# A change to a kernel

A Trainium2 kernel in raw Bass. Each change is traced through the code before it is run; then its result is given, and at the end why.

## The inputs

From the reference program:

~~~python
kernel_name = 'mk_gnn_preln_d2_gnn_r16_19786e'
_drawn_inputs = setup_inputs
def setup_inputs(seed: int=0):
    np.random.seed(seed)
    _w = jnp.asarray
    def _rec_inputs():
        import jax
        import jax.numpy as jnp
        _gk = jax.random.key(seed)
        x = -0.0001978 + 0.9998 * jax.random.normal(jax.random.fold_in(_gk, 1), (6250, 128), jnp.float32)
        _s = jax.random.randint(jax.random.fold_in(_gk, 2), (100000,), 0, 6250, jnp.int32)
        _d = jax.random.randint(jax.random.fold_in(_gk, 3), (100000,), 0, 6250, jnp.int32)
        _loop = jnp.arange(6250, dtype=jnp.int32)
        src = jnp.concatenate([_s, _d, _loop])
        dst = jnp.concatenate([_d, _s, _loop])
        _o = jnp.argsort(dst, stable=True)
        src = src[_o]
        dst = dst[_o]
        return (x, src, dst)
    x, src, dst = _rec_inputs()
    def _L0_gnn_setup():
        import jax, jax.numpy as jnp
        import numpy as np
        N_NODES = 3125
        N_EDGES = 50000
        D_MODEL = 128
        N_HEAD = 8
        key = jax.random.key(seed)
        k_e, k_x, k_q, k_k, k_v = jax.random.split(key, 5)
        bound = float(np.sqrt(6.0 / (D_MODEL + D_MODEL)))
        return {'edge_index': jax.random.randint(k_e, (2, N_EDGES), 0, N_NODES, dtype=jnp.int64), 'embeds': jax.random.normal(k_x, (N_NODES, D_MODEL), dtype=jnp.float32), 'Wq': jax.random.uniform(k_q, (D_MODEL, D_MODEL), jnp.float32, -bound, bound), 'Wk': jax.random.uniform(k_k, (D_MODEL, D_MODEL), jnp.float32, -bound, bound), 'Wv': jax.random.uniform(k_v, (D_MODEL, D_MODEL), jnp.float32, -bound, bound), 'gamma': jnp.ones((D_MODEL,), jnp.float32), 'beta': jnp.zeros((D_MODEL,), jnp.float32), 'n_head': N_HEAD}
    _L0_gnn_all = _L0_gnn_setup()
    _L0_gnn_in = {k: v for k, v in _L0_gnn_all.items() if k in ('Wq', 'Wk', 'Wv', 'gamma', 'beta')}
    del _L0_gnn_all
    def _L1_gnn_setup():
        import jax, jax.numpy as jnp
        import numpy as np
        N_NODES = 2500
        N_EDGES = 40000
        D_FEAT = 128
        key = jax.random.key(seed)
        k1, k2, k3, k4 = jax.random.split(key, 4)
        x = jax.random.normal(k1, (N_NODES, D_FEAT), dtype=jnp.float32)
        beta = jax.random.uniform(k2, (1,), dtype=jnp.float32)
        row = jax.random.randint(k3, (N_EDGES,), 0, N_NODES)
        col = (row + 1 + jax.random.randint(k4, (N_EDGES,), 0, N_NODES - 1)) % N_NODES
        edge_index = jnp.stack([row, col]).astype(jnp.int64)
        return {'x': x, 'beta': beta, 'edge_index': edge_index}
    _L1_gnn_all = _L1_gnn_setup()
    _L1_gnn_in = {k: v for k, v in _L1_gnn_all.items() if k in ('beta',)}
    del _L1_gnn_all
    return {'x': x, 'src': src, 'dst': dst, 'L0_gnn_Wq': _L0_gnn_in['Wq'], 'L0_gnn_Wk': _L0_gnn_in['Wk'], 'L0_gnn_Wv': _L0_gnn_in['Wv'], 'L0_gnn_gamma': _L0_gnn_in['gamma'], 'L0_gnn_beta': _L0_gnn_in['beta'], 'L1_gnn_beta': _L1_gnn_in['beta']}
def setup_inputs(seed=0):
    import zlib
    import numpy as np
    out = dict(_drawn_inputs(seed))
    spreads = {'L0_gnn_gamma': (1.0, 0.2), 'L0_gnn_beta': (0.0, 0.1)}
    factors = {}
    for name, (base, spread) in spreads.items():
        noise = np.random.default_rng([zlib.crc32(name.encode()), seed]).standard_normal(out[name].shape)
        drawn = base * np.exp(spread * noise) if base else spread * noise
        out[name] = jnp.asarray(drawn.astype(out[name].dtype))
    for name, factor in factors.items():
        out[name] = (out[name] * factor).astype(out[name].dtype)
    return out
~~~

## The kernel

This version passes the check below. Parts that the changes do not touch are left out, as marked.

~~~python
import concourse.bass as bass
from concourse import mybir
from contextlib import ExitStack
P = 128
N = 6250
D = 128
HEADS = 8
HD = D // HEADS
E = 206250
NBLK = (N + P - 1) // P
NPAD = NBLK * P
NBUK = NBLK + 1
TAIL = N - (NBLK - 1) * P
LASTB = NBLK - 1
STEP = 10
CHUNK = 90
SPC = CHUNK // STEP
SIGN_AT, STAGE_AT, ROWS_AT, ADDR_AT, HOT_AT, ROWI_AT = 1, 2, 5, 7, 3, 8
# ... lines 19 to 24 stand in the diff
CSTORE = 3
NCHUNK = 18
COLS = NCHUNK * CHUNK
LASTROW = E - (P - 1) * COLS
PAD_SRC = P * NBLK
BATCH = 10
BATCHES = CHUNK // BATCH
BRING = 3
GT = 4
GE = GT * P
ROW = 16
OWN = 1 << (P * CHUNK + NBUK * (ROW - 1) + ROW * P - 1).bit_length()
CG = (P * CHUNK + NBUK * (ROW - 1) + ROW * P - 1) // (ROW * P)
UPG = 4
UW = GE // UPG
UNITS = (E + NBLK * (ROW - 1 + UW - 1)) // UW
GROUPS = -(-UNITS // UPG)
# ... lines 42 to 45 left out
ROOM = CG * P * ROW
KEY, MARK, SRC_BIT = 16, 128, 1 << 30
KEYS, LOCS = (1 << 13) - 1, (1 << 8) - 1
RING0 = 8
RING1 = 12
NEAR = 4
# ... lines 52 to 58 stand in the diff
TRIO = 3
FOUR = 4
QUADS = -(-GROUPS // FOUR)
# ... lines 62 to 67 left out
PART = 7
PARTS = NBLK // PART
EARLY = 4
AW0 = D + HEADS
AW1 = D + 1
TW = D + 2
# ... lines 74 to 76 left out
i32 = mybir.dt.int32
ALU = mybir.AluOpType
ACT = mybir.ActivationFunctionType
AX_X = mybir.AxisListType.X
ds = bass.ds
def need(eng, semaphore, value):
    if isinstance(value, int) and value <= 0:
        return
    eng.wait_ge(semaphore, value)
# ... lines 86 to 94 left out
def under(ap, n):
    return ap.unsqueeze(1).broadcast_to((ap.shape[0], n, ap.shape[1]))
def sort_and_project(nc, mem, dram, ins):
    src, dst, x, wq, wk, wv, gamma, beta, cos_beta = ins
    with ExitStack() as ctx:
        def sb(name, shape, dt=f32):
            return ctx.enter_context(nc.sbuf_tensor(name, shape, dt))
        def sem(name):
            return ctx.enter_context(nc.semaphore(name))
        iota, ident, x_sb, q_sb, s_go = mem["iota"], mem["ident"], mem["x"], mem["q"], mem["go"]
        h_sb = mem["h"][:, 0:NBLK * D].rearrange("p (t f) -> p t f", f=D)
        slots, loc_f, blkid, gb_sb, cb_sb = mem["slots"], mem["loc"], mem["blkid"], mem["gb"], mem["cb"]
        PS = mem["psum"]
# ... lines 108 to 111 left out
        blk_b = sb("blk_b", [P, COLS], bf16)
        pk_f = sb("pk_f", [P, COLS])
        tri = sb("tri", [P, P])
        tri_b = sb("tri_b", [P, P], bf16)
        rest_b = sb("rest_b", [P, P], bf16)
        less_b = sb("less_b", [P, P], bf16)
        bidiag = sb("bidiag", [P, P])
        ones_b = sb("ones_b", [P, 1], bf16)
        ones_2 = sb("ones_2", [2, P], bf16)
# ... lines 121 to 124 left out
        stat = sb("stat", [P, 4, NBLK])
        row_no = mem["slot_words"][:, 0:CG * P].bitcast(f32)
        hot_words = mem["acc"][:, 0:3 * NBUK * CHUNK // 2].bitcast(bf16)
        hot = hot_words[:, 0:2 * NBUK * CHUNK].rearrange("p (r b c) -> p r b c", r=2, c=CHUNK)
        bucket_no = hot_words[:, 2 * NBUK * CHUNK:3 * NBUK * CHUNK].rearrange("p (b c) -> p b c", c=CHUNK)
# ... lines 130 to 143 left out
        cnt_row = part_room[0:1, :].rearrange("p (r k n) -> p r k n", r=2, k=CSTORE)
        to_part = part_room.bitcast(bf16)[:, 0:BRING * P * BATCH].rearrange("p (k n c) -> p k n c", k=BRING, c=BATCH)
        cnt = sb("cnt", [NBUK, NCHUNK * STEP])
        off = sb("off", [NBUK, NCHUNK * STEP])
        off_i = sb("off_i", [NBUK, 2, NCHUNK * STEP], i32)
        off_parts = sb("off_parts", [NBUK, 2, NCHUNK * STEP], bf16)
        offrow = sb("offrow", [2, 2, NBUK * STEP], bf16)
        addr = sb("addr", [P, 2, CG], i32)
        stage = sb("stage", [P, 2, CG * ROW])
        bk = sb("bk", [NBUK, 4])
        bk_i = sb("bk_i", [NBUK, 2], i32)
        n_i = sb("n_i", [NBUK, 2, NCHUNK], i32)
        edges = sb("edges", [NBUK, NCHUNK])
        rows = sb("rows", [NBUK, NCHUNK])
        before = sb("before", [NBUK, NCHUNK])
        first = sb("first", [NBUK, NCHUNK])
        edge = sb("edge", [NBUK, NCHUNK])
        delta = sb("delta", [NBUK, NCHUNK])
        step_d = sb("step_d", [NBUK, NCHUNK])
        step_i = sb("step_i", [NBUK, 2, NCHUNK], i32)
        step_b = sb("step_b", [NBUK, NCHUNK, 3], bf16)
        row_f = sb("row_f", [P, CG])
        gid = sb("gid", [1, UPG, GROUPS])
        h_now = sb("h_now", [P, 2, QT, D])
        hT = sb("hT", [P, QT * P])
        kv = sb("kv", [P, 2, QT, 2 * D])
        cnt_ps = [PS[0:1, 512 * k:512 * k + NBUK * STEP] for k in range(4)]
        place_ps = [PS[:, 512 * k:512 * k + 2 * CG * ROW] for k in range(2)]
        rank_ps = PS[:, 1024:1024 + NBUK * STEP]
        row_ps = PS[:, 1536:1536 + 3 * CG]
        base_ps = PS[0:NBUK, 2048:2049]
        first_ps = PS[0:NBUK, 2050:2050 + NCHUNK]
        step_ps = PS[0:NBUK, 2080:2080 + NCHUNK]
        gid_ps = PS[0:1, 2048:2048 + 512 * UPG].rearrange("p (k n) -> p k n", k=UPG)[:, :, 0:GROUPS]
        hT_ps = PS[:, 2048:2048 + QT * P]
        qkv_ps = [PS[:, 2560 + 512 * k:2560 + 512 * k + 3 * D] for k in range(QT)]
        qkv_all = PS[:, 2560:2560 + 512 * QT].rearrange("p (k f) -> p k f", f=512)
        s_const = sem("s_const")
        s_pool = sem("s_pool")
        s_pads = sem("s_pads")
        s_src, s_dst, s_x, s_w, s_gb = (sem(n) for n in ("s_src", "s_dst", "s_x", "s_w", "s_gb"))
        s_filler = sem("s_filler")
        s_filled = sem("s_filled")
        s_prep = sem("s_prep")
        s_hot = sem("s_hot")
# ... lines 189 to 195 stand in the diff
        s_pknow = sem("s_pknow")
        s_equal = sem("s_equal")
        s_gcount = sem("s_gcount")
        s_base = sem("s_base")
# ... lines 200 to 203 left out
        s_gid = sem("s_gid")
        s_gidread = sem("s_gidread")
        s_offc = sem("s_offc")
        s_offd = sem("s_offd")
        s_row = [sem("s_row0"), sem("s_row1")]
        s_rank = sem("s_rank")
        s_ranked = sem("s_ranked")
# ... lines 211 to 219 left out
        s_scat = [sem("s_scat0"), sem("s_scat1")]
        s_mean = sem("s_mean")
        s_sq = sem("s_sq")
        s_var = sem("s_var")
        s_std = sem("s_std")
        s_scale = sem("s_scale")
# ... lines 226 to 254 left out
        def load_ends(eng, tile, edges, done):
            for a, b in ((0, 96), (96, 112), (112, P - 1)):
                if a == 96:
                    eng.wait_ge(s_pads, 2)
                eng.dma_start(tile[a:b, :], edges[a * COLS:b * COLS].rearrange("(p c) -> p c", c=COLS)).then_inc(done, 16)
            eng.dma_start(tile[P - 1:P, 0:LASTROW],
                          edges[(P - 1) * COLS:E].rearrange("(p c) -> p c", p=1)).then_inc(done, 16)
        @block.sync
        def _(sp):
            load_ends(sp, src_i, src, s_src)
            sp.wait_ge(s_filler, 2)
            sp.dma_start(words_in(dram, 0, WHOLE), filler[:, 0:WHOLE, :]).then_inc(s_filled, 16)
            sp.dma_start(last_words(dram), filler[0:REST, WHOLE, :]).then_inc(s_filled, 16)
            for k, w in enumerate((wq, wk, wv)):
                sp.dma_start(w_sb[:, k * D:(k + 1) * D], w).then_inc(s_w, 16)
            for k, w in enumerate((gamma, beta)):
                sp.dma_start(gb_sb[:, k, :], w.rearrange("(o f) -> o f", o=1).broadcast_to((P, D))).then_inc(s_gb, 16)
# ... lines 272 to 290 stand in the diff
                    if tiles:
                        s, first_tile, n = tiles
                        sp.wait_ge(s_hnow, s + 1)
                        sp.dma_start(h_sb[:, ds(first_tile, n), :], h_now[:, half, 0:n, :]).then_inc(s_hd[half], 16)
# ... lines 295 to 301 left out
            def loads(t, r):
                if not (isinstance(t, int) and t == NCHUNK // 2 - 1):
                    sp.wait_ge(s_rank, SPC * (2 * t + r) + 1)
                    sp.dma_start(offrow[:, r:r + 1, :], dram["offs"][:, ds(2 * t + r + 2, 1), :]).then_inc(s_row[r], 16)
# ... lines 306 to 310 left out
            sp.wait_ge(s_gb, 48)
            sp.wait_ge(s_filled, 32)
        @block.gpsimd
        def _(pool):
# ... lines 315 to 349 left out
            def scatters(t, r, part):
# ... lines 351 to 356 left out
                for g in range(per * part, per * (part + 1)):
                    pool.indirect_dma_start(
                        out=words_of, out_offset=bass.IndirectOffsetOnAxis(ap=addr[:, r, g:g + 1], axis=0),
                        in_=stage[:, r, g * ROW:(g + 1) * ROW], in_offset=None).then_inc(s_scat[r], 16)
            def chunk(t, r):
                ch = 2 * t + r
                for n, b in enumerate(POOLED_AT):
# ... lines 364 to 366 left out
                    nc.gpsimd.tensor_tensor(to_place[:, k, :, :].rearrange("p c n -> p n c"), is_place[:, k, :, :],
                                            under(pk_now[:, r, BATCH * b:BATCH * (b + 1)], CG * ROW),
                                            ALU.mult).then_inc(s_pooled, 1)
                    if b in SCATTER_AT and r == 1:
                        scatters(t, 0, SCATTER_AT.index(b))
                    elif b in SCATTER_AT and not (isinstance(t, int) and t == 0):
                        scatters(t - 1, 1, SCATTER_AT.index(b))
            every_chunk(pool, chunk)
            for part in range(len(SCATTER_AT)):
                scatters(NCHUNK // 2 - 1, 1, part)
            for r in range(2):
# ... lines 378 to 385 stand in the diff
                need(pe, s_cntrow, ch - 3)
                for m in range(SPC):
# ... lines 388 to 396 stand in the diff
            pe.wait_ge(s_stepb, 1)
            for k in range(UPG):
# ... lines 399 to 418 stand in the diff
                pe.wait_ge(s_stepb, 1)
                need(pe, s_rowsread, ch)
                for g in range(CG):
                    last = nc.tensor.matmul(row_ps[:, 3 * g:3 * g + 3], start[0:NBUK, g * P:(g + 1) * P],
                                            step_b[:, ds(ch, 1), :].rearrange("p o k -> p (o k)"),
                                            start=True, stop=True)
                last.then_inc(s_rows, 1)
            def project(tiles, half, turn):
                s, first_tile, n = tiles
                if turn:
                    pe.wait_ge(s_gidread, 1)
# ... lines 430 to 434 left out
                else:
                    pe.wait_ge(s_hTc, s + 1)
                    pe.wait_ge(s_gidread, 1)
# ... lines 438 to 442 left out
            def chunk(t, r):
                ch, following, next_but_one = 2 * t + r, after(t, r, 1), after(t, r, 2)
                need(pe, s_stage, ch - 1)
                for b in range(BATCHES):
# ... lines 447 to 456 left out
                    if b in POOLED_AT:
                        pe.wait_ge(s_pooled, len(POOLED_AT) * ch + POOLED_AT.index(b) + 1)
# ... lines 459 to 461 left out
                        last = nc.tensor.matmul(place_ps[r], to_part[:, k, :, c], pieces[:, k, c, :],
                                                start=(b == 0 and c == 0), stop=(b == BATCHES - 1 and c == BATCH - 1))
# ... lines 464 to 470 stand in the diff
                rank(0, 1, m)
            pe.wait_ge(s_w, 48)
            every_chunk(pe, chunk)
# ... lines 474 to 479 stand in the diff
            act.dma_start(x_sb[0:TAIL, LASTB, :], x[LASTB * P:N, :]).then_inc(s_x, 16)
            def squares(a, b):
                act.wait_ge(s_mean, len(MEANS_AT))
                for t in range(a, min(b, NBLK)):
                    nc.scalar.activation(q_sb[:, t, :], x_sb[:, t, :], ACT.Square, bias=stat[:, 0, t:t + 1],
# ... lines 485 to 491 stand in the diff
                    per = -(-NBLK // (NCHUNK - SQUARES_AT))
                    squares(per * (ch - SQUARES_AT), per * (ch - SQUARES_AT + 1))
            act.wait_ge(s_var, 1)
            nc.scalar.activation(stat[:, 2, :], stat[:, 1, :], ACT.Sqrt).then_inc(s_std, 1)
            act.wait_ge(s_scale, 1)
            act.wait_ge(s_gid, 1)
            act.wait_ge(s_packed, 1)
            act.wait_ge(s_edge, 1)
            act.wait_ge(s_const, 10)
            def sign_of(t, r):
                nc.scalar.activation(pk_now[:, r, :], pk_f[:, ds(CHUNK * (2 * t + r), CHUNK)],
                                     ACT.Copy).then_inc(s_pknow, 1)
                nc.scalar.activation(start[0:NBUK, 0:CG * P], row_no[0:NBUK, :], ACT.Sign,
                                     bias=edge[:, ds(2 * t + r, 1)]).then_inc(s_sign, 1)
# ... lines 506 to 558 left out
        def _(dve):
            nc.vector.memset(src_i[96:P, LASTROW:COLS], PAD_SRC).then_inc(s_pads, 1)
            nc.vector.memset(dst_i[96:P, LASTROW:COLS], 0).then_inc(s_pads, 1)
            nc.vector.memset(x_sb[:, LASTB, :], 0.0).then_inc(s_pads, 1)
            nc.vector.memset(ones_b[:, :], 1.0).then_inc(s_prep, 1)
            nc.vector.memset(ones_2[:, :], 1.0).then_inc(s_prep, 1)
            tt, ts, stt = nc.vector.tensor_tensor, nc.vector.tensor_scalar, nc.vector.scalar_tensor_tensor
            lsr = ALU.logical_shift_right
            link = Chain(dve, mem["links"])
            scratch = pk_f[:, :].bitcast(i32)
# ... lines 569 to 588 stand in the diff
            link(ts(place_no[:, :, :], over(iota[:, :], BATCH), float(OWN // P), None, ALU.add))
            dve.wait_ge(s_dst, 64)
# ... lines 591 to 621 stand in the diff
            link(stt(step_d[:, :].unsqueeze(2), first[:, :].unsqueeze(2), float(ROW), off_k[:, :, 0:1],
                     ALU.mult, ALU.subtract))
            link(tt(off_i[:, 0, :].rearrange(by_chunk, c=STEP), off_k, over(step_d[:, :], STEP), ALU.add))
# ... lines 625 to 630 stand in the diff
            stt(delta[:, :], delta[:, :], keep[0:NBUK, :], room[0:NBUK, :], ALU.mult, ALU.add).then_inc(s_delta, 1)
            ts(ge[0:NBLK, :], iota_g[0:NBLK, :], bk[0:NBLK, 2:3], None, ALU.is_ge).then_inc(s_ge, 1)
            link(nc.vector.tensor_copy(mem["unit0"][:, :], bk[0:NBLK, 2:3]))
            dve.wait_ge(s_step, 1)
            link(nc.vector.tensor_copy(step_i[:, 0, :], step_ps))
            for k, shifts in enumerate((16, 8, 0)):
                if k < 2:
                    asr = ALU.arith_shift_right
                    link(ts(step_i[:, 1, :], step_i[:, 0, :], shifts, None, asr))
                    link(ts(step_i[:, 1, :], step_i[:, 1, :], shifts, None, ALU.logical_shift_left))
                    link(nc.vector.tensor_copy(step_b[:, :, k:k + 1], step_i[:, 1, :].unsqueeze(2)))
# ... lines 642 to 647 stand in the diff
                one_hot(r, CHUNK * (2 * t + r)).then_inc(s_hot, 1)
            def pick(t, r, m):
                q = SPC * (2 * t + r) + m
                dve.wait_ge(s_rank, q + 1)
                need(dve, s_split, 6 * (2 * t + r - 1) + 1)
                nc.vector.reduce_max(pos_f[:, m * STEP:(m + 1) * STEP], rank_ps.rearrange("p (b c) -> p c b", c=STEP),
                                     AX_X).then_inc(s_ranked, 1)
            def row_numbers(t, r):
                dve.wait_ge(s_rows, 2 * t + r + 1)
                need(dve, s_addr, 2 * t + r)
                nc.vector.reduce_sum(row_f[:, :], row_ps.rearrange("p (g k) -> p g k", k=3), AX_X).then_inc(s_rowsread, 1)
            def split(t, r):
                ch = 2 * t + r
                n = 6 * ch
                dve.wait_ge(s_ranked, SPC * (ch + 1))
                nc.vector.tensor_copy(pos[:, :], pos_f[:, :]).then_inc(s_split, 1)
                dve.wait_ge(s_split, n + 1)
                ts(pos_r[:, :], pos[:, :], ROW.bit_length() - 1, P - 1, lsr, ALU.bitwise_and).then_inc(s_split, 1)
                ts(pos_g[:, :], pos[:, :], (ROW * P).bit_length() - 1, ROW.bit_length() - 1,
                   lsr, ALU.logical_shift_left).then_inc(s_split, 1)
                ts(pos_s[:, :], pos[:, :], ROW - 1, None, ALU.bitwise_and).then_inc(s_split, 1)
                dve.wait_ge(s_split, n + 4)
                tt(place_b[:, r, :], pos_g[:, :], pos_s[:, :], ALU.add).then_inc(s_split, 1)
                ts(part_of[:, r, :], pos_r[:, :], float(OWN // P), None, ALU.add).then_inc(s_split, 1)
# ... lines 672 to 676 left out
            def chunk(t, r):
                ch, following, next_but_one = 2 * t + r, after(t, r, 1), after(t, r, 2)
                dve.wait_ge(s_split, 6 * ch + 6)
                for b in range(BATCHES):
                    k, q, col = b % BRING, BATCHES * ch + b, BATCH * b
                    dve.wait_ge(s_used, q + 1)
                    tt(is_place[:, k, :, :], under(place_b[:, r, col:col + BATCH], CG * ROW),
                       place_no[:, 0:CG * ROW, :], ALU.is_equal).then_inc(s_equal, 1)
                    if following:
                        pick(*following, b)
                    tt(to_part[:, k, :, :], under(part_of[:, r, col:col + BATCH], P),
                       place_no[:, :, :], ALU.is_equal).then_inc(s_topart, 1)
# ... lines 689 to 694 left out
                    for half in range(2):
                        tiles = tiles_of(t, r, half)
                        if tiles and b == PROJECT_AT[half] + 2:
                            s, first_tile, n = tiles
                            dve.wait_ge(s_qkv, s + 1)
                            nc.vector.tensor_copy(q_sb[:, ds(first_tile, n), :],
# ... lines 701 to 720 stand in the diff
        step(i, i % ring, i // ring)
    with eng.Fori(peel, whole) as t:
        for u in range(ring):
# ... lines 724 to 728 left out
class BlockNumbers:
    def __init__(self, nc, eng, blkid, ring, span, ahead):
        self.nc, self.eng, self.blkid = nc, eng, blkid
        self.ring, self.span, self.ahead = ring, span, ahead
        self.turn, self.part, self.first, self.held = None, None, None, ()
    def __call__(self, i, u, t, h):
        part = u // self.span
# ... lines 736 to 781 left out
def hand_names(dram):
    per, step = P // GT, HAND1 * GT // (P // 4)
    rows = dram["names"].rearrange("k a c -> (k a) c")
    return rows[2 * step - 1:step * (HANDS1 + 1):step, :].rearrange("(o n) c -> o n c", o=1)
def layer0_edges(nc, mem, dram):
    with ExitStack() as ctx:
        def sb(name, shape, dt=f32):
            return ctx.enter_context(nc.sbuf_tensor(name, shape, dt))
        def sem(name):
            return ctx.enter_context(nc.semaphore(name))
        iota, ident, q_sb, s_go = mem["iota"], mem["ident"], mem["q"], mem["go"]
        slots, loc_f, blkid, acc = mem["slots"], mem["loc"], mem["blkid"], mem["acc"]
        acc = acc[:, 0:NBLK * AW0]
        part_no = mem["part_no"]
        PS = mem["psum"]
        G = sb("kv_rows", [P, RING0, GT, 2 * D])
        idx = sb("idx_ring", [P, RING0, GT], i32)
        hot = sb("hot0", [P, NEAR, GE])
        hotT = sb("hotT0", [P, NEAR, GE])
        own = sb("own0", [P, RING0, GE], u8)
        rows = sb("rows0", [FOUR, RING0 // FOUR, GE], bf16)
# ... lines 803 to 807 left out
        vx = sb("vx0", [P, NEAR, GT, AW0])
        Q_ps = [PS[:, 512 * k:512 * k + GE] for k in range(NEAR)]
        B_ps = [PS[:, 512 * k:512 * k + GE] for k in (4, 5)]
        S_ps = [PS[:, 512 * k:512 * k + HALF * AW0].rearrange("p (h f) -> p h f", h=HALF) for k in (6, 7)]
        tile_ps = PS[:, 0:SLABS * P].rearrange("p (k e) -> p k e", e=P)
        word_ps = PS[:, 2048:2048 + SLABS * P].rearrange("p (k e) -> p k e", e=P)
        words = hot.rearrange("p r e -> p (r e)")[:, 0:SLABS * P].rearrange("p (k c) -> p k c", c=P)
        s_ids = sem("s_ids0")
# ... lines 816 to 821 stand in the diff
        s_turned = sem("s_turned0")
        s_bytile = sem("s_bytile0")
        s_stored = sem("s_stored0")
        s_row = [sem(f"s_row0_{k}") for k in range(RING0 // FOUR)]
        s_pick = sem("s_pick")
        s_spread = sem("s_spread0")
        s_hot = sem("s_hot0")
# ... lines 829 to 885 left out
        def _(act):
# ... lines 887 to 895 left out
            act.wait_ge(s_decoded, 1)
# ... lines 897 to 914 left out
        def _(pe):
            for n, (a, b) in enumerate(LOADS):
                pe.wait_ge(s_words[n], 32 if b == SLABS else 16)
                for k in range(a, b):
# ... lines 919 to 925 stand in the diff
            last.then_inc(s_turned, 1)
            pe.wait_ge(s_bytile, 2)
            pe.wait_ge(s_pick, 1)
            block_3_on = BlockNumbers(nc, pe, blkid, RING0, IDS0, 3)
            def step(i, u, t):
# ... lines 931 to 944 left out
                if inside(i - 3):
                    k = (u - 3) % NEAR
                    pe.wait_ge(s_vx, i - 2)
                    pe.wait_ge(s_hot, i - 2)
# ... lines 949 to 956 left out
        def _(dve):
            nc.vector.tensor_copy(pick_row[:, :, :], over(ident[0:FOUR, 0:FOUR], P)).then_inc(s_pick, 1)
            link = Chain(dve, mem["links"])
            flat_ps = word_ps.rearrange("p k e -> p (k e)").bitcast(i32)
# ... lines 961 to 972 stand in the diff
            def add_unit(i, u, t, h):
                g = i - 4
# ... lines 975 to 977 left out
                need(dve, s_acc, UPG * g + h)
                sums = acc[:, ds(blk * AW0, AW0)]
                nc.vector.tensor_tensor(sums, sums, S_ps[h // HALF][:, h % HALF, :], ALU.add).then_inc(s_acc, 1)
            def step(i, u, t):
                if inside(i + 4):
# ... lines 983 to 987 left out
                    nc.vector.tensor_scalar(hotT[:, k, :], B_ps[u % 2], part_no[:, 0:1], None,
                                            ALU.is_equal).then_inc(s_hotT, 1)
# ... lines 990 to 1026 left out
def between_layers(nc, mem, dram):
    with ExitStack() as ctx:
        def sb(name, shape, dt=f32):
            return ctx.enter_context(nc.sbuf_tensor(name, shape, dt))
        def sem(name):
            return ctx.enter_context(nc.semaphore(name))
        x_sb, q_sb, gb, cb = mem["x"], mem["q"], mem["gb"], mem["cb"]
        h_sb = mem["h"][:, 0:NBLK * D].rearrange("p (t f) -> p t f", f=D)
        acc = mem["acc"][:, 0:NBLK * AW0].rearrange("p (t f) -> p t f", f=AW0)
# ... lines 1036 to 1045 left out
        s_sq = sem("s_sq1")
        s_var = sem("s_var1")
        s_std = sem("s_std1")
# ... lines 1049 to 1057 left out
        def _(sp):
            rows = dram["h1"].rearrange("(t p) f -> p t f", p=P)
# ... lines 1060 to 1099 left out
        def _(dve):
            link = Chain(dve, mem["links"])
            tt, ts = nc.vector.tensor_tensor, nc.vector.tensor_scalar
            heads = "p t (h d) -> p t h d"
            def mean_of(src, a, b):
                link(nc.vector.reduce_sum(mean[:, a:b], src[:, a:b, :], AX_X))
                ts(nmean[:, a:b], mean[:, a:b], -1.0 / D, None, ALU.mult).then_inc(s_mean, 1)
            def scale_of(n, eps):
                dve.wait_ge(s_sq, PARTS * n)
                dve.wait_ge(s_mean, PARTS * n)
                ts(var[:, :], var[:, :], 1.0 / D, eps, ALU.mult, ALU.add).then_inc(s_var, 1)
                dve.wait_ge(s_std, n)
                link(nc.vector.reciprocal(rstd[:, :], std[:, :]))
                tt(shift[:, :], nmean[:, :], rstd[:, :], ALU.mult).then_inc(s_rstd, 1)
            link(ts(rden[:, :, :], acc[:, :, D:AW0], 1e-8, None, ALU.add))
            link(nc.vector.reciprocal(rden[:, :, :], rden[:, :, :]))
            for c in range(PARTS):
                a, b = PART * c, PART * (c + 1)
                link(tt(q_sb[:, a:b, :].rearrange(heads, d=HD), acc[:, a:b, 0:D].rearrange(heads, d=HD),
                        rden[:, a:b, :].unsqueeze(3).broadcast_to((P, PART, HEADS, HD)), ALU.mult))
                link(tt(q_sb[:, a:b, :], q_sb[:, a:b, :], h_sb[:, a:b, :], ALU.add))
                mean_of(q_sb, a, b)
            nc.vector.memset(table[:, :, D:D + 1], 1.0)
            scale_of(1, 1e-6)
            for c in range(PARTS):
# ... lines 1125 to 1130 stand in the diff
            def table_of(n):
                a, b = halves[n]
                dve.wait_ge(s_std, n + 3)
                link(ts(std[:, a:b], std[:, a:b], 1e-30, None, ALU.max))
                link(nc.vector.reciprocal(rstd[:, a:b], std[:, a:b]))
                nc.vector.tensor_copy(table[:, a:b, D + 1:TW], rstd[:, a:b].unsqueeze(2)).then_inc(s_tab, 1)
            for c in range(PARTS):
# ... lines 1138 to 1141 left out
                if c in (EARLY - 1, PARTS - 1):
                    last.then_inc(s_var, 1)
# ... lines 1144 to 1155 left out
def layer1_edges(nc, mem, dram):
    with ExitStack() as ctx:
        def sb(name, shape, dt=f32):
            return ctx.enter_context(nc.sbuf_tensor(name, shape, dt))
        def sem(name):
            return ctx.enter_context(nc.semaphore(name))
        iota, ident, q_sb, s_go = mem["iota"], mem["ident"], mem["q"], mem["go"]
        slots, loc_f, blkid, cb = mem["slots"], mem["loc"], mem["blkid"], mem["cb"]
        acc = mem["h"]
        hotT = mem["acc"][:, 0:RING1 * GE].rearrange("p (r e) -> p r e", e=GE)
        PS = mem["psum"]
# ... lines 1167 to 1173 left out
        hot = sb("hot1", [P, RING1, P, GT], bf16)
# ... lines 1175 to 1195 left out
        first_ps = [PS[:, 512 * k:512 * k + GROUPS] for k in range(UPG)]
# ... lines 1197 to 1204 left out
        s_hot = sem("s_hot1")
# ... lines 1206 to 1313 left out
        def _(pe):
# ... lines 1315 to 1317 left out
            for k in range(UPG):
                part = starts[:, GROUPS * k:GROUPS * (k + 1)]
# ... lines 1320 to 1363 left out
        def _(dve):
# ... lines 1365 to 1398 left out
            def step(i, u, t):
# ... lines 1400 to 1423 left out
                if inside(i - 4):
                    w, v = (u - 4) % RING1, (u - 4) % SOON
                    before = 0.0 if isinstance(i, int) and i == 4 else tops[:, (u - 5) % RING1, UPG - 1, 1:2]
# ... lines 1427 to 1446 left out
def finish(nc, mem, out):
    with ExitStack() as ctx:
# ... lines 1449 to 1451 left out
        x_sb, q_sb = mem["x"], mem["q"]
        acc = mem["h"][:, :].rearrange("p (t f) -> p t f", f=AW1)
# ... lines 1454 to 1456 left out
        def _(dve):
# ... lines 1458 to 1460 left out
            for a, b in ((0, half), (half, NBLK)):
                link(nc.vector.tensor_tensor(q_sb[:, a:b, :], acc[:, a:b, 0:D], over(den[:, a:b], D), ALU.mult))
                nc.vector.tensor_tensor(q_sb[:, a:b, :], q_sb[:, a:b, :], x_sb[:, a:b, :], ALU.add).then_inc(s_res, 1)
# ... lines 1464 to 1470 left out
            sp.dma_start(out[LASTB * P:N, :], q_sb[0:TAIL, LASTB, :]).then_inc(s_out, 16)
            sp.wait_ge(s_out, 48)
_INS = ["x", "src", "dst", "L0_gnn_Wq", "L0_gnn_Wk", "L0_gnn_Wv", "L0_gnn_gamma", "L0_gnn_beta", "L1_gnn_beta"]
# ... lines 1474 to 1480 stand in the diff
        "names": nc.dram_tensor("tile_names", (WHOLE, 4, P), i32).ap(),
        "kv": nc.dram_tensor("kv_table", (NPAD, 2 * D), f32).ap(),
        "h1": nc.dram_tensor("h1_table", (NPAD, TW), f32).ap(),
    }
    with ExitStack() as ctx:
        def sb(name, shape, dt=f32):
            return ctx.enter_context(nc.sbuf_tensor(name, shape, dt))
        mem = {
# ... lines 1489 to 1495 left out
            "blkid": sb("blkid", [1, UNITS], i32),
            "acc": sb("acc", [P, max(NBLK * AW0, 3 * CHUNK * NBUK // 2)]),
            "gb": sb("gb_sb", [P, 2, D]),
# ... lines 1499 to 1502 left out
            "psum": ctx.enter_context(nc.psum_tensor("psum", [P, 4096], f32)),
        }
        mem["go"] = ctx.enter_context(nc.semaphore("s_go"))
        mem["links"] = {"semaphore": ctx.enter_context(nc.semaphore("s_links")), "count": 0}
# ... lines 1507 to 1526 left out
~~~

## The check

Each version is built for the chip and then run in the instruction-level simulator with its race detector on. The run must end, and the outputs must be finite and agree with the reference within bounds. A version can fail by a data race, a semaphore race, a deadlock, NaN or inf, wrong values, a read of memory that it has not written, or a refusal by the build. The simulator fills memory that was never written with NaN and refuses most reads of bytes that still belong to an earlier tile.

## Change 1, to the kernel above

~~~diff
--- before.py
+++ after.py
@@ -19,6 +19,8 @@
 POOLED_AT = (1, 3, 5, 7)
 SCATTER_AT = (3, 5, 7)
 MULTIPLIED = CHUNK // STEP - len(POOLED_AT)
+LAST_COUNTED = 2
+GID_AT = 5
 TURN_AT, PROJECT_AT, MEANS_AT, SQUARES_AT = (0, 4), (2, 6), (5, 6, 7), 9
 LEAD, PEEL = 2, 2
 QT = 2
@@ -52,7 +54,7 @@
 SLABS = -(-NT // P)
 WHOLE = NT // P
 REST = NT - WHOLE * P
-LOADS = ((0, 4), (4, 8), (8, SLABS))
+LOADS = ((0, 1), (1, 8), (8, SLABS))
 FILL_STEP = (N - SLABS * P) // (P - 1)
 SOON = 4
 IDS0, IDS1 = 4, 4
@@ -189,7 +191,6 @@
         s_cnt = sem("s_cnt")
         s_cntrow = sem("s_cntrow")
         s_cntd = [sem("s_cntd0"), sem("s_cntd1")]
-        s_cntb = sem("s_cntb")
         s_packed = sem("s_packed")
         s_edge = sem("s_edge")
         s_sign = sem("s_sign")
@@ -272,19 +273,19 @@
             sp.dma_start(cb_sb[:, 0:1], cos_beta.rearrange("(o f) -> o f", o=1).broadcast_to((P, 1))).then_inc(s_gb, 16)
             for g in range(NCHUNK // CSTORE):
                 sp.wait_ge(s_cntrow, CSTORE * (g + 1))
-                sp.dma_start(dram["counts"][g * CSTORE:(g + 1) * CSTORE, :].rearrange("(o k) n -> o k n", o=1),
-                             cnt_row[:, g % 2, :, :]).then_inc(s_cntd[g % 2], 16)
+                for k in range(CSTORE):
+                    ch = (g * CSTORE + k + LAST_COUNTED) % NCHUNK
+                    sp.dma_start(cnt[:, ch * STEP:(ch + 1) * STEP],
+                                 cnt_row[:, g % 2, k, :].rearrange("o (b j) -> o b j", j=STEP)).then_inc(s_cntd[g % 2], 16)
+            sp.wait_ge(s_offc, 1)
             for r in range(2):
-                sp.wait_ge(s_cntd[r], 16 * (NCHUNK // CSTORE // 2))
-            sp.dma_start(cnt[:, :].rearrange("b (k j) -> b k j", j=STEP),
-                         dram["counts"].rearrange("k (b j) -> b k j", j=STEP)).then_inc(s_cntb, 16)
-            sp.wait_ge(s_offc, 1)
+                for part in range(2):
+                    sp.dma_start(offrow[part:part + 1, r, :].rearrange("o (b j) -> o b j", j=STEP),
+                                 off_parts[:, part, r * STEP:(r + 1) * STEP]).then_inc(s_row[r], 16)
             for part in range(2):
                 sp.dma_start(dram["offs"][part].rearrange("k (b j) -> b k j", j=STEP),
                              off_parts[:, part, :].rearrange("b (k j) -> b k j", j=STEP)).then_inc(s_offd, 16)
             sp.wait_ge(s_offd, 32)
-            for r in range(2):
-                sp.dma_start(offrow[:, r:r + 1, :], dram["offs"][:, r:r + 1, :]).then_inc(s_row[r], 16)
             def stores(t, r):
                 for half in range(2):
                     tiles = tiles_of(t, r, half)
@@ -378,8 +379,7 @@
                 pool.wait_ge(s_scat[r], 16 * CG * (NCHUNK // 2))
         @block.tensor
         def _(pe):
-            pe.wait_ge(s_const, 9)
-            pe.wait_ge(s_prep, 5)
+            pe.wait_ge(s_prep, 2)
             pe.sem_inc(s_used, BRING)
             for ch in range(NCHUNK):
                 pe.wait_ge(s_hot, ch + 1)
@@ -388,9 +388,28 @@
                     last = nc.tensor.matmul(cnt_ps[ch % 4], ones_b[:, :], hot[:, ch % 2, :, m * STEP:(m + 1) * STEP],
                                             start=(m == 0), stop=(m == SPC - 1))
                 last.then_inc(s_cnt, 1)
+            pe.wait_ge(s_const, 9)
+            pe.wait_ge(s_prep, 5)
+            pe.wait_ge(s_gcount, 1)
+            nc.tensor.matmul(first_ps, tri[0:NBUK, 0:NBUK], rows[:, :], start=True, stop=True).then_inc(s_base, 1)
             pe.wait_ge(s_gcount, 2)
-            nc.tensor.matmul(base_ps, tri[0:NBUK, 0:NBUK], bk[:, 1:2], start=True, stop=True)
-            nc.tensor.matmul(first_ps, tri[0:NBUK, 0:NBUK], rows[:, :], start=True, stop=True).then_inc(s_base, 1)
+            nc.tensor.matmul(base_ps, tri[0:NBUK, 0:NBUK], bk[:, 1:2], start=True, stop=True).then_inc(s_base, 1)
+            pe.wait_ge(s_cntrow, NCHUNK)
+            pe.wait_ge(s_hot, NCHUNK)
+            def rank(t, r, m):
+                ch = 2 * t + r
+                need(pe, s_ranked, SPC * ch + m)
+                if m == 0:
+                    pe.wait_ge(s_hot, NCHUNK - LAST_COUNTED + ch + 1)
+                    pe.wait_ge(s_row[r], 16 * t + 32)
+                    nc.tensor.matmul(rank_ps, ones_2[:, :], offrow[:, r, :], start=True, stop=False)
+                else:
+                    for part in (rest_b, less_b):
+                        nc.tensor.matmul(rank_ps, part[:, :], hot[:, r, :, (m - 1) * STEP:m * STEP],
+                                         start=False, stop=True, skip_group_check=True)
+                nc.tensor.matmul(rank_ps, tri_b[:, :], hot[:, r, :, m * STEP:(m + 1) * STEP],
+                                 start=False, stop=True, skip_group_check=m > 0).then_inc(s_rank, 1)
+            rank(0, 0, 0)
             pe.wait_ge(s_delta, 1)
             nc.tensor.matmul(step_ps, bidiag[0:NBUK, 0:NBUK], delta[:, :], start=True, stop=True).then_inc(s_step, 1)
             pe.wait_ge(s_ge, 1)
@@ -399,20 +418,6 @@
                 last = nc.tensor.matmul(gid_ps[:, k, :], ones_b[0:NBLK, :], ge[0:NBLK, GROUPS * k:GROUPS * (k + 1)],
                                         start=True, stop=True)
             last.then_inc(s_gid, 1)
-            pe.wait_ge(s_cntrow, NCHUNK)
-            def rank(t, r, m):
-                ch = 2 * t + r
-                need(pe, s_ranked, SPC * ch + m)
-                if m == 0:
-                    pe.wait_ge(s_hot, NCHUNK + ch + 1)
-                    pe.wait_ge(s_row[r], 16 * t + 16)
-                    nc.tensor.matmul(rank_ps, ones_2[:, :], offrow[:, r, :], start=True, stop=False)
-                else:
-                    for part in (rest_b, less_b):
-                        nc.tensor.matmul(rank_ps, part[:, :], hot[:, r, :, (m - 1) * STEP:m * STEP],
-                                         start=False, stop=True, skip_group_check=True)
-                nc.tensor.matmul(rank_ps, tri_b[:, :], hot[:, r, :, m * STEP:(m + 1) * STEP],
-                                 start=False, stop=True, skip_group_check=m > 0).then_inc(s_rank, 1)
             def rows_of(t, r):
                 ch = 2 * t + r
                 pe.wait_ge(s_sign, ch + 1)
@@ -464,7 +469,7 @@
                     last.then_inc(s_used, 1)
                     if following and b == ROWS_AT:
                         rows_of(*following)
-            for m in range(SPC):
+            for m in range(1, SPC):
                 rank(0, 0, m)
             rows_of(0, 0)
             for m in range(LEAD):
@@ -474,6 +479,7 @@
             pe.wait_ge(s_rowsread, NCHUNK)
         @block.scalar
         def _(act):
+            act.wait_ge(s_src, 64)
             load_ends(act, dst_i, dst, s_dst)
             act.dma_start(x_sb[:, 0:LASTB, :], x[0:LASTB * P, :].rearrange("(t p) f -> p t f", p=P)).then_inc(s_x, 16)
             act.wait_ge(s_pads, 3)
@@ -485,7 +491,7 @@
                                          accum_out=stat[:, 1, t:t + 1]).then_inc(s_sq, 1)
             for ch in range(NCHUNK):
                 g = ch // CSTORE
-                need(act, s_cntd[g % 2], 16 * (g // 2))
+                need(act, s_cntd[g % 2], 16 * CSTORE * (g // 2))
                 act.wait_ge(s_cnt, ch + 1)
                 nc.scalar.activation(cnt_row[:, g % 2, ch % CSTORE, :], cnt_ps[ch % 4], ACT.Copy).then_inc(s_cntrow, 1)
                 if ch >= SQUARES_AT:
@@ -569,20 +575,23 @@
             dve.wait_ge(s_src, 64)
             link(ts(scratch, src_i[:, :], 7, None, lsr))
             link(nc.vector.tensor_copy(blk_b[:, :], scratch))
+            dve.wait_ge(s_const, 1)
+            def one_hot(r, col):
+                return tt(hot[:, r, :, :], under(blk_b[:, ds(col, CHUNK)], NBUK), bucket_no, ALU.is_equal)
+            for n in range(2):
+                one_hot(n % 2, CHUNK * (n + LAST_COUNTED)).then_inc(s_hot, 1)
             dve.wait_ge(s_const, 9)
             stt(tri_b[:, :], ident[:, :], float(OWN), tri[:, :], ALU.mult, ALU.add).then_inc(s_prep, 1)
             ts(less_b[:, :], ident[:, :], -float(OWN), None, ALU.mult).then_inc(s_prep, 1)
             ts(rest_b[:, :], tri[:, :], -1.0, 1.0, ALU.mult, ALU.add).then_inc(s_prep, 1)
             dve.wait_ge(s_filler, 1)
             ts(fill_i, fill_i, KEY, SRC_BIT, ALU.logical_shift_left, ALU.bitwise_or).then_inc(s_filler, 1)
-            def one_hot(r, col):
-                return tt(hot[:, r, :, :], under(blk_b[:, ds(col, CHUNK)], NBUK), bucket_no, ALU.is_equal)
-            for ch in range(NCHUNK):
-                need(dve, s_cnt, ch - 1)
-                one_hot(ch % 2, CHUNK * ch).then_inc(s_hot, 1)
-                if ch in MEANS_AT:
-                    a = MEANS_AT.index(ch) * NBLK // len(MEANS_AT)
-                    b = (MEANS_AT.index(ch) + 1) * NBLK // len(MEANS_AT)
+            for n in range(2, NCHUNK):
+                need(dve, s_cnt, n - 1)
+                one_hot(n % 2, CHUNK * ((n + LAST_COUNTED) % NCHUNK)).then_inc(s_hot, 1)
+                if n in MEANS_AT:
+                    a = MEANS_AT.index(n) * NBLK // len(MEANS_AT)
+                    b = (MEANS_AT.index(n) + 1) * NBLK // len(MEANS_AT)
                     dve.wait_ge(s_x, 32)
                     link(nc.vector.reduce_sum(stat[:, 0, a:b], x_sb[:, a:b, :], AX_X))
                     ts(stat[:, 0, a:b], stat[:, 0, a:b], -1.0 / D, None, ALU.mult).then_inc(s_mean, 1)
@@ -591,31 +600,19 @@
             link(ts(src_i[:, :], src_i[:, :], P - 1, (SRC_BIT >> KEY) + MARK, ALU.bitwise_and, ALU.bitwise_or))
             link(ts(scratch, dst_i[:, :], KEY, SRC_BIT, ALU.logical_shift_left, ALU.bitwise_or))
             tt(scratch, scratch, src_i[:, :], ALU.bitwise_or).then_inc(s_packed, 1)
-            dve.wait_ge(s_sq, NBLK)
-            ts(stat[:, 1, :], stat[:, 1, :], 1.0 / D, 1e-5, ALU.mult, ALU.add).then_inc(s_var, 1)
-            dve.wait_ge(s_std, 1)
-            link(nc.vector.reciprocal(stat[:, 3, :], stat[:, 2, :]))
-            tt(stat[:, 0, :], stat[:, 0, :], stat[:, 3, :], ALU.mult).then_inc(s_scale, 1)
             dve.wait_ge(s_packed, 1)
             by_chunk = "p (k c) -> p k c"
-            dve.wait_ge(s_cntb, 16)
+            for r in range(2):
+                dve.wait_ge(s_cntd[r], 16 * CSTORE * (NCHUNK // CSTORE // 2))
             link(nc.vector.reduce_sum(edges[:, :], cnt[:, :].rearrange(by_chunk, c=STEP), AX_X))
             link(ts(n_i[:, 0, :], edges[:, :], float(ROW - 1), None, ALU.add))
             link(ts(n_i[:, 1, :], n_i[:, 0, :], ROW.bit_length() - 1, None, lsr))
             nc.vector.tensor_copy(rows[:, :], n_i[:, 1, :]).then_inc(s_gcount, 1)
             dve.wait_ge(s_gcount, 1)
-            link(nc.vector.reduce_sum(bk[:, 0:1], edges[:, :], AX_X))
-            link(ts(bk_i[:, 0:1], bk[:, 0:1], float(ROW - 1 + UW - 1), None, ALU.add))
-            link(ts(bk_i[:, 1:2], bk_i[:, 0:1], UW.bit_length() - 1, None, lsr))
-            nc.vector.tensor_copy(bk[:, 1:2], bk_i[:, 1:2]).then_inc(s_gcount, 1)
             link(nc.vector.memset(off[:, :], 0.0))
             link(nc.vector.tensor_tensor_scan(off[:, :], cnt[:, :], off[:, :], 0.0, ALU.add, ALU.add))
             link(tt(off[:, :], off[:, :], cnt[:, :], ALU.subtract))
-            link(nc.vector.memset(delta[:, :], 0.0))
-            link(nc.vector.tensor_tensor_scan(before[:, :], edges[:, :], delta[:, :], 0.0, ALU.add, ALU.add))
-            link(tt(before[:, :], before[:, :], edges[:, :], ALU.subtract))
             dve.wait_ge(s_base, 1)
-            link(nc.vector.tensor_copy(bk[:, 2:3], base_ps))
             link(nc.vector.tensor_copy(first[:, :], first_ps))
             ts(edge[:, :], first[:, :], -1.0, 0.5, ALU.mult, ALU.add).then_inc(s_edge, 1)
             off_k = off[:, :].rearrange(by_chunk, c=STEP)
@@ -625,6 +622,15 @@
             link(ts(off_i[:, 1, :], off_i[:, 0, :], 255, None, ALU.bitwise_and))
             link(nc.vector.tensor_copy(off_parts[:, 1, :], off_i[:, 1, :]))
             tt(off_parts[:, 0, :], off_i[:, 0, :], off_i[:, 1, :], ALU.subtract).then_inc(s_offc, 1)
+            link(nc.vector.reduce_sum(bk[:, 0:1], edges[:, :], AX_X))
+            link(ts(bk_i[:, 0:1], bk[:, 0:1], float(ROW - 1 + UW - 1), None, ALU.add))
+            link(ts(bk_i[:, 1:2], bk_i[:, 0:1], UW.bit_length() - 1, None, lsr))
+            nc.vector.tensor_copy(bk[:, 1:2], bk_i[:, 1:2]).then_inc(s_gcount, 1)
+            link(nc.vector.memset(delta[:, :], 0.0))
+            link(nc.vector.tensor_tensor_scan(before[:, :], edges[:, :], delta[:, :], 0.0, ALU.add, ALU.add))
+            link(tt(before[:, :], before[:, :], edges[:, :], ALU.subtract))
+            dve.wait_ge(s_base, 2)
+            link(nc.vector.tensor_copy(bk[:, 2:3], base_ps))
             link(ts(bk[:, 3:4], bk[:, 2:3], float(UW), None, ALU.mult))
             link(stt(delta[:, :], first[:, :], -float(ROW), before[:, :], ALU.mult, ALU.add))
             link(ts(delta[:, :], delta[:, :], bk[:, 3:4], None, ALU.add))
@@ -642,6 +648,11 @@
                     link(tt(step_i[:, 0, :], step_i[:, 0, :], step_i[:, 1, :], ALU.subtract))
                 else:
                     nc.vector.tensor_copy(step_b[:, :, k:k + 1], step_i[:, 0, :].unsqueeze(2)).then_inc(s_stepb, 1)
+            dve.wait_ge(s_sq, NBLK)
+            ts(stat[:, 1, :], stat[:, 1, :], 1.0 / D, 1e-5, ALU.mult, ALU.add).then_inc(s_var, 1)
+            dve.wait_ge(s_std, 1)
+            link(nc.vector.reciprocal(stat[:, 3, :], stat[:, 2, :]))
+            tt(stat[:, 0, :], stat[:, 0, :], stat[:, 3, :], ALU.mult).then_inc(s_scale, 1)
             def hot_of(t, r):
                 need(dve, s_rank, SPC * (2 * t + r - 1))
                 need(dve, s_ranked, SPC * (2 * t + r - 1))
@@ -701,20 +712,20 @@
                                                   qkv_all[:, 0:n, 0:D]).then_inc(s_q, 1)
                 if following:
                     split(*following)
-            hot_of(0, 0)
-            hot_of(0, 1)
             for m in range(SPC):
                 pick(0, 0, m)
+                if m == GID_AT:
+                    dve.wait_ge(s_gid, 1)
+                    link(ts(gid[:, :, :], gid_ps, -1.0, None, ALU.add))
+                elif m == GID_AT + 1:
+                    nc.vector.tensor_copy(blkid.rearrange("p (k n) -> p k n", k=UPG), gid[:, :, :]).then_inc(s_gidread, 1)
             split(0, 0)
             row_numbers(0, 0)
-            dve.wait_ge(s_gid, 1)
-            link(ts(gid[:, :, :], gid_ps, -1.0, None, ALU.add))
-            nc.vector.tensor_copy(blkid.rearrange("p (k n) -> p k n", k=UPG), gid[:, :, :]).then_inc(s_gidread, 1)
             every_chunk(dve, chunk)
             dve.wait_ge(s_gidread, 1)
             dve.wait_ge(s_q, 2 * (NCHUNK - 4))
-            dve.wait_ge(s_gb, 48)
-            link(tt(x_sb[:, :, :], x_sb[:, :, :], under(gb_sb[:, 1, :], NBLK), ALU.add))
+            dve.wait_ge(s_scat[1], 16 * CG * (NCHUNK // 2))
+            link(nc.vector.memset(mem["acc"][:, 0:NBLK * AW0], 0.0))
 def walk(eng, step, ring, first=-2, drain=4, peel=1):
     whole = (GROUPS - ring) // ring
     for i in range(first, peel * ring):
@@ -816,6 +827,7 @@
         s_words = [sem(f"s_words_{k}") for k in range(len(LOADS))]
         s_across = sem("s_across")
         s_decoded = sem("s_decoded")
+        s_local = sem("s_local")
         s_idx = sem("s_idx0")
         s_gat = [sem(f"s_gat0_{k}") for k in range(RING0)]
         s_part = sem("s_part0")
@@ -919,7 +931,7 @@
                     w = min(P, NT - k * P)
                     last = nc.tensor.transpose(word_ps[:, k, 0:w], words[0:w, k, :], ident[0:w, 0:w])
                 last.then_inc(s_across, 1)
-            pe.wait_ge(s_decoded, len(LOADS))
+            pe.wait_ge(s_local, len(LOADS))
             for k in range(SLABS):
                 w = min(P, NT - k * P)
                 last = nc.tensor.transpose(tile_ps[0:w, k, :], loc_f[:, k * P:k * P + w], ident[:, :])
@@ -961,12 +973,12 @@
             for n, (a, b) in enumerate(LOADS):
                 a, b = a * P, min(b * P, NT)
                 dve.wait_ge(s_across, n + 1)
-                link(nc.vector.tensor_scalar(loc_f[:, a:b].bitcast(i32), flat_ps[:, a:b], LOCS, None, ALU.bitwise_and))
-                link(nc.vector.tensor_scalar(loc_f[:, a:b], loc_f[:, a:b].bitcast(i32), -float(MARK), None, ALU.add))
                 nc.vector.tensor_scalar(slots[:, a:b], flat_ps[:, a:b], KEY, KEYS, ALU.logical_shift_right,
                                         ALU.bitwise_and).then_inc(s_decoded, 1)
+                link(nc.vector.tensor_scalar(loc_f[:, a:b].bitcast(i32), flat_ps[:, a:b], LOCS, None, ALU.bitwise_and))
+                nc.vector.tensor_scalar(loc_f[:, a:b], loc_f[:, a:b].bitcast(i32), -float(MARK), None,
+                                        ALU.add).then_inc(s_local, 1)
             nc.vector.tensor_scalar(names, names, KEY, KEYS, ALU.logical_shift_right, ALU.bitwise_and).then_inc(s_decoded, 1)
-            link(nc.vector.memset(acc[:, :], 0.0))
             dve.wait_ge(s_part, 1)
             dve.wait_ge(s_ids, 16 * 4)
             block_4_back = BlockNumbers(nc, dve, blkid, RING0, IDS0, -4)
@@ -1125,6 +1137,7 @@
                 a, b = PART * c, PART * (c + 1)
                 dve.wait_ge(s_norm, c + 1)
                 link(tt(q_sb[:, a:b, :], q_sb[:, a:b, :], under(gb[:, 0, :], PART), ALU.mult))
+                link(tt(x_sb[:, a:b, :], x_sb[:, a:b, :], under(gb[:, 1, :], PART), ALU.add))
                 link(tt(x_sb[:, a:b, :], x_sb[:, a:b, :], q_sb[:, a:b, :], ALU.add))
                 mean_of(x_sb, a, b)
             scale_of(2, 1e-5)
@@ -1474,7 +1487,6 @@
 def program(nc, x, src, dst, wq, wk, wv, gamma, beta, cos_beta, out):
     dram = {
         "sorted": nc.dram_tensor("sorted_edges", (WORDS + NCHUNK * ROOM,), f32).ap(),
-        "counts": nc.dram_tensor("column_counts", (NCHUNK, NBUK * STEP), f32).ap(),
         "offs": nc.dram_tensor("column_offsets", (2, NCHUNK, NBUK * STEP), bf16).ap(),
         "loc_rows": nc.dram_tensor("loc_rows", (GROUPS, GE), bf16).ap(),
         "own": nc.dram_tensor("own_rows", (QUADS, P, FOUR * GE), u8).ap(),
~~~

### Trace

1. Hunks in order.
 - New `LAST_COUNTED = 2`, `GID_AT = 5`; `LOADS` becomes (0,1),(1,8),(8,SLABS).
 - `s_cntb` and DRAM `counts` go; counts go straight from `cnt_row` to `cnt`, and the first two `offrow` slots come straight from `off_parts`.
 - PE counts after `s_prep` 2; `first_ps` and `base_ps` get separate `s_base` increments; `rank(0,0,0)` moves up.
 - ACT waits `s_src` 64 before loading dst; its `s_cntd` wait is tripled.
 - DVE builds the one-hots in rotated order and early, moves `bk`, `before` and the `stat` work later, and reads `gid_ps` inside the pick loop.
 - The zeroing of `acc` moves to the end of sorting; the beta add moves to `between_layers`.
 - Layer 0 gains `s_local` and swaps the decode order.

2. Rotation. Chunk (n+2)%18 goes to slot n%2: n=0 is chunk 2 in slot 0, n=9 is chunk 11 in slot 1, n=16 is chunk 0 in slot 0, n=17 is chunk 1 in slot 1. So slots 0 and 1 end holding chunks 0 and 1, which replaces the two removed `hot_of` calls. `rank` waits `NCHUNK - LAST_COUNTED + ch + 1`: 17 for ch 0, 18 for ch 1, 19 for ch 2, whose `hot_of` is the 19th increment. Reuse at n=2 needs `s_cnt` 1, that is count 0 complete. The numbers agree.

3. Does the early one-hot read `bucket_no` before it is written? `dve.wait_ge(s_const, 1)` guards it, but the Pool line that raises `s_const` first is left out. Nothing printed settles it. `ones_b` is covered: `s_prep` 2 follows the memsets of `ones_b` and `ones_2`; `tri_b` and the rest are covered by the later waits for 9 and 5.

4. Counts DMA. There are 6 groups of 3 DMAs. ACT at g=2 waits 48, at g=4 waits 96; DVE waits 16*3*3 = 144 on each semaphore, which is the total. Source [1,50,10] and destination [50,10] both hold 500 elements, each with its partitions in dim 0. Both cover `b` then `j`, so `cnt[b, ch*10+j]` gets the right value. DVE has waited for these reads before `to_part` overwrites the shared `part_room`.

5. `offrow`. Two DMAs per slot give 32; `rank` at t=0 waits 32, at t=1 waits 48 after one `loads`, at t=8 waits 160 after eight. `loads` rewrites a slot only after `s_rank` shows its m=0 matmul done, and `s_offd` 32 precedes the DRAM reads. The last pair is skipped in `loads`. Closed.

6. Could `first_ps` and `base_ps`, both in bank 4, collide? DVE copies `first_ps` after `s_base` 1; PE writes `base_ps` only after `s_gcount` 2, which DVE raises after that linked copy. Then `base_ps` is read after `s_base` 2, and `step_ps` is written after `s_delta`. Separated by these waits.

7. Deadlock around the moved work. PE stops at `rank(0,0,0)` for `s_row[0]` 32, which SP sends after `s_offc`; DVE raises that needing only `s_base` 1, issued earlier. DVE then gives `s_gcount` 2, gets `s_base` 2 (before rank in PE order), gives `s_delta`, and later waits `s_sq` and `s_std`; ACT finishes its count loop without any of these. At pick 5 DVE waits `s_gid`, raised before ranks 1 to 8. No cycle.

8. Reading `gid_ps` (banks 4 to 7) during ranking: PE writes rank in bank 2 and rows in bank 3, and `project` waits `s_gidread` before touching banks 4 and up. Closed there.

9. `acc` zeroing. It covers 49*136 = 6664 words over `hot` and `bucket_no` (6750 words). The last `pick` has waited for every `s_rank`, so PE has read the last `hot`. `s_scat[1]` waits 16*6*9 = 864, the full count. The memset is linked, so `add_unit` later finds zeros.

10. Beta. `x_sb + gb[:,1,:]` now comes just before adding `q_sb`, with the same order of float adds. DVE loses its `s_gb` wait, yet SP still has `sp.wait_ge(s_gb, 48)` at the end of sorting, before `between_layers`, where `gb[:,0,:]` was already read.

11. Decode order. `slots` now raises `s_decoded` before `loc_f`, and PE's transposes of `loc_f` wait `s_local` 3. ACT's `s_decoded` 1 now promises only slots 0..127 instead of 0..511; its later lines are left out.

12. Now `LOADS` against the banks. `word_ps` starts at column 2048, which is bank 4; a slab is 128 fp32 columns and a bank 512, so slabs 0–3 lie in bank 4, 4–7 in bank 5, 8–11 in bank 6. The old cuts at 4 and 8 fell on bank edges. The new cut at 1 falls inside bank 4.

13. Trip n=0: PE transposes slab 0 into bank 4 and raises `s_across` to 1. DVE passes `dve.wait_ge(s_across, n + 1)` and reads `flat_ps[:, 0:128]` twice, for `slots` and for `loc_f`. Trip n=1 on PE: the only printed wait is `pe.wait_ge(s_words[n], ...)`, a DMA semaphore; then slabs 1, 2 and 3 are written to bank 4. Does anything hold PE until DVE has read? `s_decoded` and `s_local` are raised by DVE, but PE's first wait on either is `pe.wait_ge(s_local, len(LOADS))`, after all the transposes. Nothing closes it.

14. The columns are disjoint, so no value is overwritten. The Trainium skill's PSUM page says TensorE writing and VectorE reading one bank in one quadrant at once raises `PSUM_COLLISION` even at disjoint columns. All four quadrants are involved here. A late second load may keep them apart in time, but that is timing and not an order. At n=2 slab 8 starts bank 6, so only the new cut is affected.

15. Weighing. The sorting changes close on their counts. The remaining fault is an unordered TensorE write and VectorE read of bank 4 in layer 0's decode, which a race detector tracking banks should report. Doubt remains if the detector compares only bytes or actual overlap in time. Forecast: a data race of the bank-conflict kind.

Verdict before the run: it fails with a data race (chance of passing: 30 in 100).

### Result

The version failed with a data race.

~~~text
PsumBankConflict: PSUM bank conflict (core 0): PE WRITE(psum) and the earlier DVE READ(psum) both use PSUM bank 4, partitions 0-31, and nothing orders them: the earlier instruction is DVE instruction #760 and engine PE is only synchronized with DVE instructions through #757.
Prior Instruction I-6251 : DVE TensorScalarPtr out=[dt.int32@slot_words_set+1668:[[3336, 128], [1, 128]]] in=[dt.int32@psum_set+2048:[[4096, 128], [1, 128]], 255] op0=AluOpType.bitwise_and reverse0=False op1=AluOpType.bypass reverse1=False apply_transpose=False is_tensor_scalar_addr=False is_scalar_tensor_tensor=False is_tensor_tensor_scan=False negate_second_output=False  update:S[s_links]++1
Current Instruction I-4886 :  PE Matmult wait:S[s_words_1]>=16 out=[dt.float32@psum_set+2176:[[4096, 128], [1, 128]]] in=[dt.float32@ident_set:[[128, 128], [1, 128]], dt.float32@hot0_set+128:[[2048, 128], [1, 128]]] start_tensor_calc=True stop_tensor_calc=True is_transpose=True tile_size=(128, 128) tile_position=(0, 0) 
~~~

## Trying a fix

Steps 12 to 14 found this fault. The PE write at column 2176 is slab 1, waiting only for `s_words_1`; DVE #760 reads bank 4 from 2048 with constant 255. PE is synchronized through #757. The cut at 1 is the slip; bank-edge cuts supply the separation.

~~~diff
--- before.py
+++ after.py
@@ -55,5 +55,5 @@
 WHOLE = NT // P
 REST = NT - WHOLE * P
-LOADS = ((0, 1), (1, 8), (8, SLABS))
+LOADS = ((0, 4), (4, 8), (8, SLABS))
 FILL_STEP = (N - SLABS * P) // (P - 1)
 SOON = 4
~~~

Slabs 0 to 3 are all written to bank 4 before `s_across` reaches 1, and later loads start at banks 5 and 6, so no transpose enters a bank that DVE is reading. `s_decoded` 1 again promises slots 0 to 511 to ACT. The new decode order, early `acc` zeroing and moved beta add remain. Their order closes in the printed lines; left-out readers and the later phases carry the remaining risk. Chance of passing: 85 in 100.

The patched version passed the check.

The run confirms that cuts on bank edges remove the conflict under the check; the patched version was not run on a chip. It cures the fault and adds no wait. It gives up one part of the change, the one-slab first load, and with it the overlap of decoding slab 0 with loading slabs 1 to 3. A PE wait on DVE's reads before slab 1 would have kept that cut, untested. The rest of the change stays.

## Why change 1 failed

The rule is that a TensorE write and a VectorE read of one PSUM bank and quadrant need an order between them, disjoint columns included; it is in the message and on the Trainium skill's PSUM page. The passing kernel's PE loop had no wait on DVE either, but its cuts at columns 2560 and 3072 fell on bank edges. A chip would be harmed whenever the two accesses overlap in time; how often was not run.

The trace in hindsight. The trace's forecast was right, and its cause is the reported one. Steps 12 and 13 decided it, and step 14 gave the rule.

Recounted: 144 for each `s_cntd`, 160 for the last `s_row` wait, 864 for `s_scat[1]`, and 6664 against 6750 words.

The result settles the doubt in step 15: the detector reports unordered accesses by two engines to one bank and quadrant even where the bytes differ. Steps 3 and 11 rested partly on left-out lines, the Pool increment of `s_const` and the later ACT lines. The patched version keeps the early one-hots of step 3 and passes. It gives `s_decoded` 1 its old range of slots 0 to 511 back, so whether ACT could do with slots 0 to 127 was not tested. No run showed a second fault.

To carry over. When a change moves the cut points of a pipelined PSUM load that one engine writes while another reads, convert each cut to a bank. Where a cut falls inside a bank and both engines touch the same quadrant of it, the next write needs to be ordered after the earlier read, by a wait on the reader or through another engine, even though the columns are disjoint.
